# A change to a kernel

A Trainium2 kernel in raw Bass. Each change is traced through the code before it is run; then its result is given, and at the end why.

## The inputs

From the reference program:

~~~python
kernel_name = 'mk_conv_attn_hybrid_d4_conv_nchw512_r2_e3ce12'
~~~

The reference program's inputs, by name, type and shape:

~~~text
x: float32 [4, 256, 32, 32]
L0_conv_g_w: float32 [1, 256]
L0_conv_g_b: float32 [1]
L0_conv_theta_w: float32 [1, 256]
L0_conv_theta_b: float32 [1]
L0_conv_phi_w: float32 [1, 256]
L0_conv_phi_b: float32 [1]
L0_conv_w_w: float32 [256, 1]
L0_conv_w_b: float32 [256]
L0_conv_bn_gamma: float32 [256]
L0_conv_bn_beta: float32 [256]
L0_conv_bn_mean: float32 [256]
L0_conv_bn_var: float32 [256]
L0_conv_fc1_w: float32 [32, 256]
L0_conv_fc2_w: float32 [256, 32]
L1_conv_Wq: float32 [256, 256]
L1_conv_Wkv: float32 [512, 256]
L1_conv_Wo: float32 [256, 256]
L1_conv_bo: float32 [256]
L2_attn_ip_w: float32 [256, 256]
L2_attn_ip_b: float32 [256]
L2_attn_fw_ln_g: float32 [2, 256]
L2_attn_fw_ln_b: float32 [2, 256]
L2_attn_fw_slow_w: float32 [2, 776, 256]
L2_attn_fw_out_w: float32 [2, 256, 256]
L2_attn_ff_ln_g: float32 [256]
L2_attn_ff_ln_b: float32 [256]
L2_attn_ff_w1: float32 [1024, 256]
L2_attn_ff_b1: float32 [1024]
L2_attn_ff_w2: float32 [256, 1024]
L2_attn_ff_b2: float32 [256]
L2_ffn_input_patterns: float32 [1024, 256]
L2_ffn_process_input_weights: float32 [512, 1024]
L2_ffn_process_values: float32 [512, 128]
L2_ffn_output_input_weights: float32 [1024, 128]
L2_ffn_output_patterns: float32 [1024, 256]
L3_attn_w_qkv: float32 [256, 768]
L3_attn_conv_w: float32 [8, 8]
L3_attn_conv_b: float32 [8]
L3_attn_bn_gamma: float32 [8]
L3_attn_bn_beta: float32 [8]
L3_attn_w_out: float32 [256, 256]
L3_attn_b_out: float32 [256]
L3_ffn_w1: float32 [8, 256, 512]
L3_ffn_b1: float32 [8, 512]
L3_ffn_w2: float32 [8, 512, 256]
L3_ffn_b2: float32 [8, 256]
L3_ffn_wg: float32 [256, 8]
L3_ffn_bg: float32 [8]
~~~

## The kernel

This version passes the check below. Parts that the changes do not touch are left out, as marked.

~~~python
from contextlib import ExitStack
import concourse.bass as bass
from concourse import mybir
ALU = mybir.AluOpType
ACT = mybir.ActivationFunctionType
AX = mybir.AxisListType
F32 = mybir.dt.float32
P = 128
B, C, HW = 4, 256, 1024
T = B * HW
CH = C // P
GROUP = 512
# ... lines 13 to 15 left out
HEADS, DH = 8, 32
# ... lines 17 to 42 left out
class Core:
    def __init__(self, nc, ctx, d):
# ... lines 45 to 50 left out
        self.psum = ctx.enter_context(nc.psum_tensor("psum", [P, 8, 512], F32))
        self.bank = [self.psum[:, i, :] for i in range(8)]
    def sb(self, name, shape, ctx=None):
        return (ctx or self.ctx).enter_context(self.nc.sbuf_tensor(name, shape, F32))
# ... lines 55 to 64 left out
    def const(self, name, lo=0, hi=P):
        return self.K[lo:hi, CONST[name], :]
# ... lines 67 to 85 left out
def conv_stage(k):
# ... lines 87 to 89 left out
    with ExitStack() as ctx:
        sb = lambda n, s: k.sb(n, s, ctx)
# ... lines 92 to 98 left out
        TH = sb("c_TH", [P, HW])
# ... lines 100 to 108 left out
        mv = sb("c_mv", [P, CH, 2])
# ... lines 110 to 119 left out
        s_w, s_map, s_th, s_pool, s_fc1, s_hid, s_fc2, s_exp, s_gst, s_gavg, s_gvar, s_gsd, s_pg, s_img = (
            k.sem("s_c_" + n) for n in "w map th pool fc1 hid fc2 exp gst gavg gvar gsd pg img".split())
        s_var, s_std, s_vps, s_vm, s_ops, s_om, s_dch = (
            k.sem("s_c_" + n) for n in "var std vps vm ops om dch".split())
        bank = k.bank
        with nc.Block() as block:
# ... lines 126 to 171 left out
            def _(act):
# ... lines 173 to 175 left out
                with act.Fori(0, B) as b:
                    act.wait_ge(s_map, b + 1)
                    for n in range(2):
                        act.activation(G[:, 512 * n:512 * n + 512], bank[3 * n + 2][:, :], ACT.Identity,
                                       bias=rep_b[:, 2:3])
                        last = act.activation(TH[:, 512 * n:512 * n + 512], bank[3 * n][:, :], ACT.Identity,
                                              bias=rep_b[:, 0:1])
# ... lines 183 to 196 left out
            def _(dve):
# ... lines 198 to 210 left out
                with dve.Fori(0, B) as b:
                    own.clear()
                    dve.wait_ge(s_th, b + 1)
                    for n in range(2):
                        own.done(dve.scalar_tensor_tensor(J[:, 0:512], bank[3 * n + 1][:, :], rep_b[:, 1:2],
                                                          G[:, 512 * n:512 * n + 512], ALU.add, ALU.mult,
                                                          accum_out=dot[:, n:n + 1]))
                    own.done(dve.tensor_tensor(dot[:, 2:3], dot[:, 0:1], dot[:, 1:2], ALU.add))
                    own.done(dve.tensor_scalar(slope[:, :], inv[:, 2, :], dot[:, 2:3], None, ALU.mult))
                    for h in range(CH):
                        xs = X[:, h, bass.ds(b * HW, HW)]
                        own.done(dve.scalar_tensor_tensor(xs, TH[:, :], slope[:, h:h + 1], xs, ALU.mult, ALU.add,
                                                          accum_out=psum_x[:, h:h + 1]))
# ... lines 224 to 263 left out
                for b in range(B):
                    for h in range(CH):
                        xs = X[:, h, b * HW:(b + 1) * HW].rearrange("p (r w) -> p r w", r=32)
                        o = om[:, h, b, :].rearrange("p (r w) -> p r w", r=W).unsqueeze(3).broadcast_to([P, W, W, 2])
                        for r in range(2):
                            v = xs[:, 2 + r:30:2, 2:30].rearrange("p r (w c) -> p r w c", c=2)
                            last = dve.tensor_tensor(v, v, o, ALU.add)
# ... lines 271 to 273 left out
def norm_stage(k, name, src, dst, gain=None, shift=None):
    nc = k.nc
    SET = NG // 2
    with ExitStack() as ctx:
        sq = k.sb(f"{name}_sq", [P, SET, CH, GROUP], ctx)
# ... lines 279 to 281 left out
        s_eps, s_mean, s_cen, s_sq, s_msq, s_std, s_rstd, s_bc, s_out, s_shift = (
            k.sem(f"s_{name}_{n}") for n in "eps mean cen sq msq std rstd bc out shift".split())
        bank = k.bank
# ... lines 285 to 288 left out
        with nc.Block() as block:
# ... lines 290 to 293 left out
            def _(pe):
# ... lines 295 to 301 left out
                def squares(b):
                    pe.wait_ge(s_sq, SET * b + SET)
                    for h in range(CH):
                        for j in range(SET):
                            mm = pe.matmul(bank[2 + b][quarter(j), :], k.const("ones")[:, 0:32], sq[:, j, h, :],
                                           start=(h == 0), stop=(h == CH - 1))
                    mm.then_inc(s_msq, 1)
# ... lines 309 to 349 left out
            def _(dve):
# ... lines 351 to 356 left out
                def scale(g):
# ... lines 358 to 361 left out
                    else:
                        for h in range(CH):
                            to = at(dst, g)[:, h, :]
                            last = dve.scalar_tensor_tensor(to, to, k.vec(gain, h), wide(g), ALU.mult, ALU.mult)
# ... lines 366 to 378 left out
def dense_stage(k, name, w_dram, src, dst, bias=None, add=False):
# ... lines 380 to 382 left out
        s_w, s_mm, s_out = (k.sem(f"s_{name}_{n}") for n in "w mm out".split())
        bank = k.bank
# ... lines 385 to 417 left out
def ffn_stage(k, H, Y):
# ... lines 419 to 421 left out
    with ExitStack() as ctx:
# ... lines 423 to 426 left out
        s_w, s_up, s_relu, s_down, s_out = (k.sem(f"s_ff_{n}") for n in "w up relu down out".split())
        bank = k.bank
        with nc.Block() as block:
# ... lines 430 to 455 left out
            def _(act):
                act.wait_ge(s_w, 48)
                with act.Fori(0, NG // 2) as i:
                    for u in range(2):
                        for f in range(FT):
                            act.wait_ge(s_up, i * 2 * FT + u * FT + f + 1)
                            act.activation(hid[:, u, f, :], bank[f % 4][:, :], ACT.Relu,
                                           bias=b1[:, f:f + 1]).then_inc(s_relu, 1)
# ... lines 464 to 475 left out
def fast_weight_stage(k, layer, H):
# ... lines 477 to 479 left out
    LEN = TILE // B
    with ExitStack() as ctx:
        sb = lambda n, s: k.sb(f"{n_}_{n}", s, ctx)
# ... lines 483 to 506 left out
        bank, psum = k.bank, k.psum
# ... lines 508 to 511 left out
        tokens = lambda i: H[:, :, :].rearrange("p h (b n) -> p h b n", b=B)[:, :, :, bass.ds(i * LEN, LEN)]
# ... lines 513 to 525 left out
        with nc.Block() as block:
# ... lines 527 to 574 left out
            def _(pe):
# ... lines 576 to 596 left out
                def product(left, right):
# ... lines 598 to 601 left out
                    mm.then_inc(s_t, 1)
# ... lines 603 to 636 left out
                def new_state(half):
                    for c in (2 * half, 2 * half + 1):
                        for g in range(2):
                            for j in range(4):
                                at = 64 * half + 32 * g
                                mm = pe.matmul(bank[6 + c % 2][rows(j), 128 + at:160 + at],
                                               late[rows(c), 0, P * g + 32 * j:P * g + 32 * j + 32],
                                               U[rows(c), place(g, j), :], start=True, stop=True)
                    mm.then_inc(s_ui, 1)
                def body(i, new, inv, sol, rec):
# ... lines 647 to 650 left out
                    if sol:
# ... lines 652 to 655 left out
                        pe.sem_inc(s_go, 1)
                        solve(z3x, given, s_y)
                    if rec:
                        pe.wait_ge(s_ptc, r + 1)
                        pe.wait_ge(s_m, r + 1)
                        if since(i, 4):
                            pe.wait_ge(s_fin, r)
                        pe.sem_inc(s_go, 1)
# ... lines 664 to 669 left out
                    if inv:
# ... lines 671 to 673 left out
                        pe.sem_inc(s_go, 1)
                        product(l8, l8t)
                    if sol:
                        pe.wait_ge(s_nt, s + 1)
                        pe.wait_ge(s_r0, s + 1)
                        pe.sem_inc(s_go, 1)
                        solve(ntx, first, s_ap)
                    if rec:
                        pe.wait_ge(s_ra, r * 2 + 1)
                        pe.sem_inc(s_go, 1)
# ... lines 684 to 688 left out
                    if inv:
                        pe.wait_ge(s_l2, v + 1)
                        pe.sem_inc(s_go, 1)
                        product(z1, l2)
                    if sol:
                        pe.wait_ge(s_rk, s * 2 + 1)
                        pe.sem_inc(s_go, 1)
                        solve(ntx, later, s_ap)
                    if rec:
                        pe.wait_ge(s_u, r + 1)
                        pe.wait_ge(s_late, r * 16 + 16)
                        pe.sem_inc(s_go, 1)
                        read_state()
                    if inv:
                        pe.wait_ge(s_z, v * 2 + 1)
                        pe.sem_inc(s_go, 1)
                        product(z2, l2)
                    if rec:
                        pe.wait_ge(s_o, r + 1)
                        pe.wait_ge(s_in, r + 1)
# ... lines 709 to 721 stand in the diff
                            pe.wait_ge(s_qm, i)
                        turn()
                    if sol:
                        pe.wait_ge(s_rk, s * 2 + 2)
                        pe.sem_inc(s_go, 1)
                        solve(ntx, later, s_ap)
                    if inv:
                        pe.wait_ge(s_z, v * 2 + 2)
                        pe.wait_ge(s_lo, v + 1)
                        pe.sem_inc(s_go, 1)
                        product(z3, loff)
                    if new:
                        pe.wait_ge(s_trc, i + 1)
                        pe.sem_inc(s_go, 1)
# ... lines 736 to 739 left out
                    if new:
                        pe.wait_ge(s_ga, i + 1)
                        pe.sem_inc(s_go, 1)
# ... lines 743 to 746 left out
            def _(act):
                def spread(to, of, scale, sig, at=rows):
                    for c in range(4):
                        last = act.activation(to[rows(c), :, at(c)], of[rows(c), :, :], ACT.Copy, scale=scale)
                    last.then_inc(sig, 1)
                def body(i, new, inv, sol, rec):
                    v, s, r = i - 1, i - 2, i - 3
                    if sol:
# ... lines 755 to 757 left out
                        act.activation(r0[:, :, :, :].rearrange("p n y e -> p (n y e)"), bank[2], ACT.Copy).then_inc(s_r0, 1)
                    if inv:
                        act.wait_ge(s_qk, v + 1)
                        act.activation(held[:, :, :], rhs[:, :, :], ACT.Copy).then_inc(s_hold, 1)
                        act.wait_ge(s_t, v * 5 + 1)
                        act.activation(flat(l2[:, :, :]), bank[5][:, 0:C], ACT.Copy).then_inc(s_l2, 1)
                    if new:
# ... lines 765 to 767 left out
                        act.activation(eb[:, 0, :], bank[1][:, C:C + HEADS], ACT.Exp, scale=-1.0).then_inc(s_exp, 1)
                    if rec:
                        act.wait_ge(s_late, r * 16 + 16)
                        spread(intra, late[:, 2, :].rearrange("p (n t) -> p n t", t=DH), 1.0, s_in)
                    if inv:
                        act.wait_ge(s_t, v * 5 + 3)
                        act.activation(flat(tt[:, :, :]), bank[5][:, 0:C], ACT.Copy).then_inc(s_tt, 1)
                    if new:
                        act.wait_ge(s_tr, i + 1)
                        if since(i, 1):
                            act.wait_ge(s_gb, i)
                            act.wait_ge(s_oq, i * 16)
# ... lines 780 to 794 stand in the diff
                            act.wait_ge(s_ra, s * 2)
                        act.activation(pkt[:, :], bank[2][:, 0:C], ACT.Copy).then_inc(s_ptc, 1)
                    if inv:
                        act.wait_ge(s_t, v * 5 + 5)
                        if since(i, 2):
                            act.wait_ge(s_ap, v * 3)
                        spread(ntx, bank[5][:, 0:C].rearrange("p (h j) -> p h j", j=DH), -1.0, s_nt, pair)
                k.load_table(act, ACT.Exp)
                act.wait_ge(s_zero, 3)
                bodies(body, act)
                act.wait_ge(s_fin, NT)
            @block.vector
            def _(dve):
# ... lines 808 to 836 left out
                def lower(i):
# ... lines 838 to 847 left out
                    dve.sem_inc(s_bg, 1)
                    own.mark(dve.tensor_tensor(l8[:, :, :], bg[:, :, :], small(1, HEADS), ALU.mult))
                    own.done(dve.tensor_tensor(z1[:, :, :], small(2, HEADS), l8t[:, :, :], ALU.subtract))
                    dve.sem_inc(s_l8, 1)
                def causal(i):
# ... lines 853 to 857 left out
                    dve.sem_inc(s_qm, 1)
                def corrected(r):
                    dve.wait_ge(s_ra, r * 2 + 2)
                    dve.tensor_tensor(U[:, :, :].rearrange("p (b m) e -> p b (m e)", b=2),
                                      pu[:, :, :].rearrange("p (b m) e -> p b (m e)", b=2),
                                      psum[:, 6:8, 0:128], ALU.subtract).then_inc(s_u, 1)
                def state(r):
                    dve.wait_ge(s_ui, r * 2 + 2)
                    whole = M[:, :, :, :, :].rearrange("p b s g e -> p b (s g e)")
                    dve.tensor_tensor(whole, whole, psum[:, 6:8, 128:256], ALU.add).then_inc(s_m, 1)
# ... lines 868 to 871 left out
                def solved(s):
# ... lines 873 to 882 left out
                    dve.sem_inc(s_pu, 1)
                def factor(i, n, to, before):
                    dve.wait_ge(s_t, i * 5 + n)
                    dve.tensor_tensor(to[:, :, :], result, before[:, :, :], ALU.add).then_inc(s_z, 1)
                def body(i, new, inv, sol, rec):
# ... lines 888 to 895 left out
                    if rec:
                        corrected(r)
                    if new:
                        sums(i)
                    if inv:
                        factor(v, 2, z2, z1)
                    if new:
# ... lines 903 to 914 stand in the diff
                bodies(body, dve, own.clear)
@stage
def add_stage(k, name, dst, src):
    nc = k.nc
    s = k.sem(f"s_{name}_add")
    with nc.Block() as block:
        @block.vector
        def _(dve):
            for h in range(CH):
                dve.tensor_tensor(dst[:, h, :], dst[:, h, :], src[:, h, 0:T], ALU.add).then_inc(s, 1)
            dve.wait_ge(s, CH)
def fast_weight_layer(k, H):
# ... lines 927 to 939 left out
def pattern_stage(k, H, unsure):
    nc, d = k.nc, k.d
    FAR = 2.0 ** 100
    N_IN, N_PROC, N_OUT, D_PV = 1024, 512, 1024, 128
    LAYERS = ((N_IN, 128, 2), (N_PROC, 64, 2), (N_OUT, 128, 3))
# ... lines 945 to 953 left out
    with ExitStack() as ctx:
        sb = lambda n, s: k.sb(f"pt_{n}", s, ctx)
# ... lines 956 to 976 left out
        (s_w, s_num, s_a, s_g, s_k, s_t, s_tc, s_ag, s_agc, s_y, s_yc, s_cnt, s_begun, s_trial, s_top, s_ex,
         s_dch, s_pch) = (k.sem(f"s_pt_{n}") for n in (
             "w num a g k t tc ag agc y yc cnt begun trial top ex dch pch").split())
        bank, psum = k.bank, k.psum
# ... lines 981 to 1003 left out
        with nc.Block() as block:
# ... lines 1005 to 1053 left out
            def _(pe):
                def scores(s, u):
                    n = tile(s + 1, u)
                    b = 4 * u
                    if n_act(s - 1, u):
                        pe.wait_ge(s_g, n_act(s - 1, u))
                    for c in range(2):
                        for h in range(CH):
                            mm = pe.matmul(bank[b + c], H[:, h, TILE * n:TILE * n + TILE],
                                           w_in[:, h, 512 * c:512 * c + 512], start=(h == 0), stop=(h == CH - 1))
                    mm.then_inc(s_a, 1)
# ... lines 1065 to 1135 left out
            def _(act):
                def gelu(s, u):
# ... lines 1138 to 1142 left out
                    act.activation(acts[:, lane(j), u, 0:LAYERS[layer(j)][0]], src, ACT.Gelu,
                                   accum_out=total[:, lane(j), u:u + 1]).then_inc(s_g, 1)
# ... lines 1145 to 1152 left out
                def count(s, at):
# ... lines 1154 to 1161 left out
                    for u in range(2):
                        if n_count[j, c] > 1:
                            act.wait_ge(s_cnt, 2 * n_count[j, c] - 3 + u)
                        act.activation(signs[:, u, 0:n], acts[:, lane(j), u, 0:n], ACT.Sign,
                                       bias=tb[:, lane(j), u, 0:1],
                                       accum_out=tb[:, lane(j), u, 1:2]).then_inc(s_cnt, 1)
                def weights(s):
                    j = s - 2
                    if not real(j) or layer(j) != PROC:
                        return
                    for u in range(2):
                        act.wait_ge(s_top, n_top(j, u))
                        act.activation(ex[:, u, :], acts[:, lane(j), u, 0:N_PROC], ACT.Exp,
                                       bias=top[:, u:u + 1]).then_inc(s_ex, 1)
# ... lines 1176 to 1222 left out
            def _(dve):
# ... lines 1224 to 1231 left out
                def close(j):
                    n, keep, counts = LAYERS[layer(j)]
# ... lines 1234 to 1305 left out
def search_stage(k, H):
    nc, d = k.nc, k.d
    TAKEN = -(2.0 ** 100)
    N_IN, N_PROC, N_OUT, D_PV = 1024, 512, 1024, 128
    K_IN, K_PROC, K_OUT = 128, 64, 128
    with ExitStack() as ctx:
        sb = lambda n, s: k.sb(f"ps_{n}", s, ctx)
# ... lines 1313 to 1321 left out
        ex = sb("ex", [P, N_PROC]); tot = sb("tot", [P, 2])
# ... lines 1323 to 1326 left out
        bank, psum = k.bank, k.psum
        with nc.Block() as block:
# ... lines 1329 to 1334 left out
            def _(pool):
                with pool.Fori(0, NT) as i:
                    pool.wait_ge(s_a, i + 1)
                    pool.tensor_copy(stage[:, :, :], H[:, :, bass.ds(i * TILE, TILE)]).then_inc(s_staged, 1)
            @block.tensor
            def _(pe):
                pe.wait_ge(s_w, 80)
                k.credit(pe, s_a, 1)
                with pe.Fori(0, NT) as i:
                    pe.wait_ge(s_staged, i + 1)
                    pe.wait_ge(s_go, i + 1)
# ... lines 1346 to 1350 left out
                    pe.wait_ge(s_k, i + 1)
# ... lines 1352 to 1354 left out
                    mm.then_inc(s_t, 1)
# ... lines 1356 to 1385 left out
            def _(act):
                flat = lambda ap: ap.rearrange("p b n -> p (b n)")
                k.credit(act, s_go, 1)
                with act.Fori(0, NT) as i:
                    act.wait_ge(s_a, i + 2)
                    act.activation(acts[:, :], flat(psum[:, 0:2, :]), ACT.Gelu).then_inc(s_g, 1)
                    act.wait_ge(s_t, i + 1)
                    act.activation(flat(keptT[:, :, :]), flat(psum[:, 2:4, :]), ACT.Copy).then_inc(s_tc, 1)
# ... lines 1394 to 1396 left out
                    act.activation(ex[:, :], acts[:, 0:N_PROC], ACT.Exp, bias=top[:, 0:1]).then_inc(s_ex, 1)
                    act.wait_ge(s_tp, i + 1)
                    act.activation(flat(keptT[:, 0:4, :]), bank[5], ACT.Copy).then_inc(s_tpc, 1)
                    act.wait_ge(s_ag, i + 1)
                    act.activation(agg[:, :], bank[6][:, 0:TILE], ACT.Copy).then_inc(s_agc, 1)
                    act.wait_ge(s_o, i + 1)
                    act.activation(acts[:, :], flat(psum[:, 0:2, :]), ACT.Gelu).then_inc(s_go, 1)
                    act.wait_ge(s_to, i + 1)
                    act.activation(flat(keptT[:, :, :]), flat(psum[:, 2:4, :]), ACT.Copy).then_inc(s_toc, 1)
            @block.vector
            def _(dve):
# ... lines 1408 to 1416 left out
                with dve.Fori(0, NT) as i:
# ... lines 1418 to 1420 left out
                    dve.scalar_tensor_tensor(kept[:, :], left[:, :], TAKEN, acts[:, :], ALU.is_equal,
                                             ALU.mult).then_inc(s_k, 1)
# ... lines 1423 to 1425 left out
                    dve.wait_ge(s_ex, i + 1)
# ... lines 1427 to 1431 left out
                    dve.wait_ge(s_go, i + 2)
# ... lines 1433 to 1440 left out
def head_mixing_stage(k, H):
    nc, d = k.nc, k.d
    QT_, QB = 16, 128
    NQ = QB // QT_
    NB = HW // QB
    MT = HW // P
    NPAIR = HEADS // 2
    TI = NB * NQ
    SCALE = float(DH) ** -0.5
    with ExitStack() as ctx:
        sb = lambda n, s: k.sb(f"hm_{n}", s, ctx)
        w = sb("w", [P, CH, 2 * C])
        wq = sb("wq", [P, CH, NPAIR, P])
# ... lines 1454 to 1466 stand in the diff
        ssq = sb("ssq", [P, B * TI]); ssum = sb("ssum", [P, 1])
        cbcol = sb("cbcol", [P, 1])
        lane = sb("lane", [P, CH, P])
        sums = sb("sums", [P, 1])
# ... lines 1471 to 1480 stand in the diff
        with nc.Block() as block:
            @block.sync
            def _(sp):
                sp.dma_start(wq[:, :, :, :], d["hm_wq"]).then_inc(s_w, 16)
                sp.dma_start(w[:, :, :], d["hm_w"]).then_inc(s_w, 16)
                sp.dma_start(wcol[:, :], d["hm_wcol"]).then_inc(s_w, 16)
                sp.dma_start(wrow[:, :, :], d["hm_wrow"]).then_inc(s_w, 16)
# ... lines 1488 to 1493 stand in the diff
                    pool.wait_ge(s_s, b * TI + i + 1)
                    src = q[:, :, bass.ds(i * QT_, QT_)].unsqueeze(2).broadcast_to([P, NPAIR, 2, QT_])
                    pool.tensor_tensor(qd[:, u, :, :, :], src,
                                       qmask[:, :, :].unsqueeze(1).broadcast_to([P, NPAIR, 2, QT_]),
                                       ALU.mult).then_inc(s_qd, 1)
# ... lines 1499 to 1505 stand in the diff
                with pool.Fori(0, B) as b:
                    pool.wait_ge(s_v, b + 1)
                    pool.tensor_copy(hb[:, :, :], H[:, :, bass.ds(b * HW, HW)]).then_inc(s_hb, 1)
                    pool.wait_ge(s_q_act, b * 4 + 4)
# ... lines 1510 to 1521 stand in the diff
                k.credit(pe, s_v, 1)
                k.credit(pe, s_pv_ev, 2)
                k.credit(pe, s_cp, 1)
                with pe.Fori(0, B) as b:
                    def project():
                        pe.wait_ge(s_hb, b + 1)
                        pe.wait_ge(s_pv_ev, b * NB * 2 + 2)
                        for pr in range(NPAIR):
                            for n in range(2):
                                for h in range(CH):
                                    mm = pe.matmul(bank[2 * pr + n], wq[:, h, pr, :], hb[:, h, 512 * n:512 * n + 512],
                                                   start=(h == 0), stop=(h == CH - 1))
                                mm.then_inc(s_q, 1)
                        for pr in range(NPAIR):
                            if pr % 2 == 0:
                                pe.wait_ge(s_q_dve, b * 4 + pr // 2 + 1)
                            else:
                                pe.wait_ge(s_q_act, b * 4 + pr // 2 + 1)
# ... lines 1540 to 1543 left out
                            mm.then_inc(s_k, 1)
                        pe.wait_ge(s_q_act, b * 4 + 4)
                        pe.wait_ge(s_q_dve, b * 4 + 4)
                        for m in range(MT):
                            if m == MT - 1:
                                pe.wait_ge(s_k_ev, b * 4 + 4)
                                pe.wait_ge(s_qd, b * TI + 2)
# ... lines 1551 to 1554 left out
                        mm.then_inc(s_v, 1)
                    def value_sums():
                        pe.wait_ge(s_v_ev, b * 2 + 2)
                        for h in range(CH):
                            for m in range(MT):
                                mm = pe.matmul(bank[4][:, h:h + 1], v[:, m, P * h:P * h + P], k.const("one")[:, 0:1],
                                               start=(m == 0), stop=(m == MT - 1))
                        mm.then_inc(s_vs, 1)
                        pe.wait_ge(s_vs_ev, b + 1)
                    def scores(i, u):
                        for pr in range(NPAIR):
                            for c in range(2):
                                mm = pe.matmul(bank[2 * u + c][32 * pr:32 * pr + 32, :],
                                               qd[64 * c:64 * c + 64, u, pr, :, :].rearrange("p j n -> p (j n)"),
                                               kt[64 * c:64 * c + 64, pr, :], start=True, stop=True)
# ... lines 1570 to 1582 stand in the diff
                        if free:
                            pe.wait_ge(s_ac, b * TI + i)
                        for m in range(MT):
                            mm = pe.transpose(bank[6 + m // 4][:, P * (m % 4):P * (m % 4) + P],
                                              Aq[:, u, P * m:P * m + P], k.const("ident"))
                        mm.then_inc(s_t, 1)
                    def values(n):
                        pe.wait_ge(s_ac, b * TI + n * NQ + NQ)
                        for m in range(MT):
                            for o in range(CH):
# ... lines 1593 to 1604 stand in the diff
                            if t == 1 and not first:
                                values(n - 1)
# ... lines 1607 to 1613 stand in the diff
                                turn(i - 1, 0, free=not first)
                    project()
# ... lines 1616 to 1621 stand in the diff
                    block_of_queries(NB - 1, False, True)
                    turn(TI - 1, 1)
                    values(NB - 1)
                pe.wait_ge(s_run, B * TI + 1)
                pe.wait_ge(s_dch, 1)
                for h in range(CH):
                    pe.matmul(bank[0][:, h:h + 1], lane[:, h, :], ssum[:, :], start=True, stop=True)
                    mm = pe.matmul(bank[1][:, h:h + 1], lane[:, h, :], sums[:, :], start=True, stop=True)
                mm.then_inc(s_tot, 1)
            @block.scalar
            def _(act):
                k.load_table(act, ACT.Exp)
# ... lines 1634 to 1641 stand in the diff
                                       accum_out=ssq[:, bass.ds(b * TI + i, 1)]).then_inc(s_sq, 1)
                    def keep(i, u, fresh=False):
                        act.wait_ge(s_aq, b * TI + i + 1)
                        if not fresh:
                            act.wait_ge(s_t, b * TI + i - 1)
                            act.wait_ge(s_run, b * TI + i)
                            act.wait_ge(s_sq, b * TI + i - 1)
                        act.activation(Aq[:, u, :], flat2(psum[:, 4:6, :]), ACT.Copy).then_inc(s_cp, 1)
                    for pr in range(NPAIR):
                        act.wait_ge(s_q, b * 8 + 2 * pr + 2)
                        act.activation(q[:, pr, 512:HW], bank[2 * pr + 1], ACT.Copy, scale=SCALE).then_inc(s_q_act, 1)
                    for pr in range(NPAIR):
                        act.wait_ge(s_k, b * 4 + pr + 1)
                        act.activation(kt[:, pr, :], bank[pr], ACT.Copy).then_inc(s_k_ev, 1)
# ... lines 1656 to 1678 stand in the diff
            @block.vector
# ... lines 1680 to 1687 stand in the diff
                    def maxima(i, u):
                        dve.wait_ge(s_s, b * TI + i + 3)
# ... lines 1690 to 1697 stand in the diff
                        dve.tensor_scalar(plus[:, :], Aq[:, u, :], cbcol[:, :], sums[:, :],
# ... lines 1699 to 1721 stand in the diff
                            if not (first and t == 0):
                                evacuate(i - 1, (t - 1) % NQ)
                    for pr in range(NPAIR):
                        dve.wait_ge(s_q, b * 8 + 2 * pr + 1)
                        dve.tensor_scalar(q[:, pr, 0:512], bank[2 * pr], SCALE, None, ALU.mult).then_inc(s_q_dve, 1)
                    dve.wait_ge(s_v, b + 2)
                    for m in range(2):
                        dve.tensor_copy(v[:, 4 * m:4 * m + 4, :],
# ... lines 1730 to 1735 stand in the diff
                    inverse(0, 0)
                    block_of_queries(0, True, False)
                    with dve.Fori(1, NB - 1) as n:
                        block_of_queries(n, False, False)
                    block_of_queries(NB - 1, False, True)
                    running(TI - 1, 1)
                    evacuate(TI - 1, NQ - 1)
                    outputs(NB - 1)
                dve.wait_ge(s_sq, B * TI)
                dve.tensor_reduce(ssum[:, :], ssq[:, :], AX.X, ALU.add).then_inc(s_dch, 1)
                dve.wait_ge(s_tot, 1)
# ... lines 1747 to 1756 left out
                dve.tensor_scalar(st[:, 3, :], st[:, 2, :], EPS, None, ALU.add).then_inc(s_var, 1)
                dve.wait_ge(s_sd, 1)
# ... lines 1759 to 1770 left out
def expert_stage(k, H):
# ... lines 1772 to 1775 left out
    TPH = NT // NH
# ... lines 1777 to 1781 left out
    with ExitStack() as ctx:
        sb = lambda n, s: k.sb(f"ex_{n}", s, ctx)
# ... lines 1784 to 1787 left out
        before = sb("before", [P, P])
# ... lines 1789 to 1797 left out
        at = ctx.enter_context(nc.sbuf_tensor("ex_at", [P, 2, NT], U32))
# ... lines 1799 to 1811 left out
        bank = k.bank
# ... lines 1813 to 1817 left out
        with nc.Block() as block:
            @block.sync
            def _(sp):
# ... lines 1821 to 1824 left out
                for hh in range(NH):
                    sp.dma_start(rows_in[hh].rearrange("(n p) c -> p n c", p=P),
                                 zero[:, :].unsqueeze(1).broadcast_to([P, NS, C])).then_inc(s_zeroed, 16)
# ... lines 1828 to 1830 left out
                def load(hh, s, r):
                    sp.dma_start(xs[:, r, :], rows_in[hh][bass.ds(s * P, P), :]).then_inc(s_x[r], 16)
                def keep(hh, s, r):
                    sp.wait_ge(s_y, s + (2 + hh * NS))
                    sp.dma_start(rows_out[hh][bass.ds(s * P, P), :], ys[:, r, :]).then_inc(s_st[r], 16)
# ... lines 1836 to 1878 left out
            def _(pe):
# ... lines 1880 to 1887 left out
                def tokens(hh):
                    for i in range(TPH * hh, TPH * hh + TPH):
                        if i >= 4:
                            pe.wait_ge(s_ttc, i - 3)
                        for h in range(CH):
                            mm = pe.transpose(bank[i % 4][:, P * h:P * h + P], H[:, h, P * i:P * i + P], k.const("ident"))
                        mm.then_inc(s_tt, 1)
# ... lines 1895 to 1965 left out
            def _(act):
# ... lines 1967 to 1974 left out
                with act.Fori(0, S // 2) as j:
                    for u in range(2):
# ... lines 1977 to 1979 left out
                        for f in range(FT):
                            last = act.activation(ht[:, u, f, :], bank[4 + u][:, P * f:P * f + P], ACT.Relu,
                                                  bias=b1[:, bass.ds(e, 1), f])
                        last.then_inc(s_relu, 1)
            @block.vector
            def _(dve):
# ... lines 1986 to 1988 left out
                def route(hh):
                    mine = slice(TPH * hh, TPH * hh + TPH)
# ... lines 1991 to 2051 left out
                    dve.sem_inc(s_place, 1)
# ... lines 2053 to 2125 left out
def store_stage(k, out, src=None):
# ... lines 2127 to 2129 left out
    with nc.Block() as block:
        @block.sync
        def _(sp):
            for h in range(CH):
                sp.dma_start(out[:, P * h:P * h + P, :].rearrange("b p n -> p b n"),
                             src[:, h, :].rearrange("p (b n) -> p b n", b=B)).then_inc(s, 16)
            sp.wait_ge(s, 16 * CH)
def program(nc, d, out):
    with ExitStack() as ctx:
# ... lines 2139 to 2141 left out
        H = k.sb("H", [P, CH, T])
        fast_weight_layer(k, H)
        pattern_layer(k, H)
        norm_stage(k, "ln4", k.X, H)
        head_mixing_stage(k, H)
        dense_stage(k, "ho", k.d["hm_out"], H, k.X, bias="b_out", add=True)
        norm_stage(k, "ln5", k.X, H)
        expert_stage(k, H)
        store_stage(k, out)
def constants():
    import numpy as np
    i, j = np.arange(P)[:, None], np.arange(P)[None, :]
    same = lambda n: i // n == j // n
    m = {
# ... lines 2156 to 2162 stand in the diff
    eight = r // 8 == c // 8
    m["small"] = np.concatenate([eight & (r < c), eight & (r > c), r == c, r <= c], 1)
    m["off"] = np.concatenate([~eight & (r > c)] * 4, 1)
    return np.ascontiguousarray(np.stack([m[n].astype(np.float32) for n in CONST], 1))
def layout(inputs):
    import numpy as np
    a = {n: np.asarray(v) for n, v in inputs.items()}
    halves = lambda v: v.reshape(CH, P).T
    rows = lambda w: w.reshape(w.shape[0] // P, P, w.shape[1]).transpose(1, 0, 2)
    per_head = lambda v: np.repeat(v, DH)
# ... lines 2173 to 2202 left out
    start = np.zeros((3, 2, 6), np.float32)
    for row, (n, keep, slope) in enumerate(((1024, 128, 2.884), (512, 64, 2.884), (1024, 128, 3.3))):
        width = 400 / (0.3989 * 0.206 * n)
        middle = 2 * keep - 1 - n
        start[row, 0] = -np.array([slope, 0, slope - width, 0, slope + width, 0]) / n
        start[row, 1] = [0, 0, 0, middle + 800, 0, middle - 800]
    out["pt_start"] = np.repeat(start[None], P, 0)
    num = np.stack([np.arange(8), np.arange(8) + 0.5])
    out["pt_num"] = np.repeat(num[None].astype(np.float32), P, 0)
    out["pt_in"] = rows(a["L2_ffn_input_patterns"].T)
    out["pt_proc"] = rows(a["L2_ffn_process_input_weights"].T)
    out["pt_val"] = rows(a["L2_ffn_process_values"])
    out["pt_oi"] = a["L2_ffn_output_input_weights"].T
# ... lines 2216 to 2226 stand in the diff
    out["ex_w2"] = a["L3_ffn_w2"].reshape(8, 4, P, C).transpose(2, 0, 1, 3)
    out["ex_b1"] = a["L3_ffn_b1"].reshape(8, 4, P).transpose(2, 0, 1)
    out["ex_b2"] = np.repeat(a["L3_ffn_b2"][None], P, 0)
    out["ex_wg"] = rows(a["L3_ffn_wg"])
    out["ex_bg"] = np.repeat(a["L3_ffn_bg"][None], P, 0)
    num = np.concatenate([np.arange(16) * 128, np.arange(40)])
    out["ex_num"] = np.repeat(num[None].astype(np.float32), P, 0)
    out["ex_before"] = np.triu(np.ones((P, P), np.float32), 1)
    out["ff_b1"] = a["L2_attn_ff_b1"].reshape(-1, P).T
    return {n: np.ascontiguousarray(w) for n, w in out.items()}
# ... lines 2237 to 2248 left out
~~~

## The check

Each version is built for the chip and then run in the instruction-level simulator with its race detector on. The run must end, and the outputs must be finite and agree with the reference within bounds. A version can fail by a data race, a semaphore race, a deadlock, NaN or inf, wrong values, a read of memory that it has not written, or a refusal by the build. The simulator fills memory that was never written with NaN and refuses most reads of bytes that still belong to an earlier tile.

## Change 1, to the kernel above

~~~diff
--- before.py
+++ after.py
@@ -709,13 +709,14 @@
                         inside()
                         pe.sem_inc(s_go, 1)
                         new_state(0)
-                        pe.wait_ge(s_ui, r * 2 + 1)
-                        pe.sem_inc(s_go, 1)
-                        new_state(1)
                     if inv:
                         pe.wait_ge(s_tt, v + 1)
                         pe.sem_inc(s_go, 1)
                         product(tt, l2)
+                    if rec:
+                        pe.wait_ge(s_ui, r * 2 + 1)
+                        pe.sem_inc(s_go, 1)
+                        new_state(1)
                     if new:
                         pe.wait_ge(s_qk, i + 1)
                         if since(i, 1):
@@ -780,15 +781,15 @@
                         act.activation(tr[:, 0, :, :], bank[4][:, 0:C].rearrange("p (g t) -> p g t", g=2), ACT.Copy)
                         act.activation(tr[:, 1:3, :, :], bank[3][:, :].rearrange("p (y g t) -> p y g t", y=2, g=2),
                                        ACT.Copy).then_inc(s_trc, 1)
-                    if rec:
-                        act.wait_ge(s_m, r + 2)
-                        act.activation(tokens(r), bank[6][:, 256:512].rearrange("p (g b t) -> p g b t", g=2, b=B),
-                                       ACT.Copy).then_inc(s_fin, 1)
                     if inv:
                         act.wait_ge(s_z, v * 2 + 2)
                         if since(i, 2):
                             act.wait_ge(s_y, v)
                         spread(z3x, z3, 1.0, s_zx, pair)
+                    if rec:
+                        act.wait_ge(s_m, r + 2)
+                        act.activation(tokens(r), bank[6][:, 256:512].rearrange("p (g b t) -> p g b t", g=2, b=B),
+                                       ACT.Copy).then_inc(s_fin, 1)
                     if sol:
                         act.wait_ge(s_pt, s + 1)
                         if since(i, 3):
@@ -903,12 +904,12 @@
                         softmax(i)
                     if sol:
                         solution(s, 1)
-                    if rec:
-                        state(r)
                     if inv:
                         if since(i, 2):
                             dve.wait_ge(s_y, v)
                         factor(v, 4, z3, z2)
+                    if rec:
+                        state(r)
                     if sol:
                         solved(s)
                 dve.memset(M[:, :, :, :, :].rearrange("p b s g e -> p (b s g e)"), 0.0).then_inc(s_m, 1)
@@ -1454,13 +1455,14 @@
         wcol = sb("wcol", [P, HEADS])
         wrow = sb("wrow", [P, CH, HEADS])
         qmask = sb("qmask", [P, 2, QT_])
-        kron = sb("kron", [P, HEADS, QT_])
+        HQ, PITCH = QT_ // 2, HW + 4
+        kron = sb("kron", [P, HEADS, HQ])
         hb = sb("hb", [P, CH, HW])
         q = sb("q", [P, NPAIR, HW]); kt = sb("kt", [P, NPAIR, 512]); v = sb("v", [P, MT, C])
         qd = sb("qd", [P, 2, NPAIR, 2, QT_])
-        ex = sb("ex", [P, 2, HW])
-        nm = sb("nm", [P, 2]); rsum = sb("rsum", [P, 2]); rinv = sb("rinv", [P, 2])
-        mix = sb("mix", [P, 2, HEADS * QT_])
+        ex = sb("ex", [P, 2, PITCH]); sorted_ = sb("sorted", [P, 2, PITCH])
+        nm = sb("nm", [P, 2]); rinv = sb("rinv", [P, 2])
+        mix = sb("mix", [P, 2, HEADS * HQ])
         Aq = sb("Aq", [P, 2, HW])
         A = sb("A", [P, MT, HEADS, QB])
         junk = sb("junk", [P, HW])
@@ -1471,10 +1473,10 @@
         plus = sb("plus", [P, HW])
         vsum = sb("vsum", [P, B, CH])
         st = sb("st", [P, 8, CH]); toff = sb("toff", [P, CH, B])
-        names = ("w kron hb q q_act q_dve k k_ev v v_ev vs vs_ev qd s nm ex rinv mix aq cp sq run t ac pv pv_ev "
-                 "tot var sd dch pch").split()
-        (s_w, s_kron, s_hb, s_q, s_q_act, s_q_dve, s_k, s_k_ev, s_v, s_v_ev, s_vs, s_vs_ev, s_qd, s_s, s_nm, s_ex, s_rinv,
-         s_mix, s_aq, s_cp, s_sq, s_run, s_t, s_ac, s_pv, s_pv_ev, s_tot, s_var, s_sd, s_dch, s_pch) = (
+        names = ("w kron hb q q_act q_dve k k_ev v v_ev vs vs_ev qd s nm ex mv rinv mix aq cp sq run t ac pv pv_ev "
+                 "tot var sd go dch pch").split()
+        (s_w, s_kron, s_hb, s_q, s_q_act, s_q_dve, s_k, s_k_ev, s_v, s_v_ev, s_vs, s_vs_ev, s_qd, s_s, s_nm, s_ex, s_mv, s_rinv,
+         s_mix, s_aq, s_cp, s_sq, s_run, s_t, s_ac, s_pv, s_pv_ev, s_tot, s_var, s_sd, s_go, s_dch, s_pch) = (
              k.sem(f"s_hm_{n}") for n in names)
         bank, psum = k.bank, k.psum
         flat2 = lambda ap: ap.rearrange("p b n -> p (b n)")
@@ -1488,6 +1490,12 @@
                 sp.dma_start(qmask[:, :, :], d["hm_qmask"]).then_inc(s_w, 16)
                 sp.dma_start(cbcol[:, :], d["hm_cbcol"]).then_inc(s_w, 16)
                 sp.dma_start(lane[:, :, :], d["hm_lane"]).then_inc(s_w, 16)
+                with sp.Fori(0, B * TI // 2) as j:
+                    for u in range(2):
+                        sp.wait_ge(s_ex, j * 2 + u + 1)
+                        for r in range(2):
+                            sp.dma_start(sorted_[64 * r:64 * r + 64, u, 0:HW + 1], ex[r:P:2, u, 0:HW + 1]
+                                         ).then_inc(s_mv, 16)
             @block.gpsimd
             def _(pool):
                 def masked(b, i, u):
@@ -1499,7 +1507,7 @@
                 def weights(b, i, u):
                     pool.wait_ge(s_rinv, b * TI + i + 1)
                     pool.tensor_tensor(mix[:, u, :], kron[:, :, :].rearrange("p g n -> p (g n)"),
-                                       rinv[:, u:u + 1].broadcast_to([P, HEADS * QT_]), ALU.mult).then_inc(s_mix, 1)
+                                       rinv[:, u:u + 1].broadcast_to([P, HEADS * HQ]), ALU.mult).then_inc(s_mix, 1)
                 pool.wait_ge(s_w, 112)
                 pool.wait_ge(s_kron, 1)
                 k.credit(pool, s_s, 2)
@@ -1510,12 +1518,15 @@
                     pool.wait_ge(s_q_dve, b * 4 + 4)
                     masked(b, 0, 0)
                     masked(b, 1, 1)
-                    with pool.Fori(0, TI // 2 - 1) as j:
+                    masked(b, 2, 0)
+                    with pool.Fori(0, TI // 2 - 2) as j:
                         for u in range(2):
-                            masked(b, j * 2 + u + 2, u)
                             weights(b, j * 2 + u, u)
-                    for u in range(2):
-                        weights(b, TI - 2 + u, u)
+                            masked(b, j * 2 + u + 3, 1 - u)
+                    weights(b, TI - 4, 0)
+                    masked(b, TI - 1, 1)
+                    for i in range(TI - 3, TI):
+                        weights(b, i, i % 2)
             @block.tensor
             def _(pe):
                 pe.wait_ge(s_w, 112)
@@ -1570,13 +1581,16 @@
                         mm.then_inc(s_s, 1)
                     def mixed(i, u, more):
                         if more:
-                            pe.wait_ge(s_qd, b * TI + i + 3)
-                            pe.wait_ge(s_ex, b * TI + i + 1)
+                            pe.wait_ge(s_qd, b * TI + i + 4)
+                            pe.wait_ge(s_ex, b * TI + i + 2)
                         pe.wait_ge(s_mix, b * TI + i + 1)
                         pe.wait_ge(s_cp, b * TI + i + 1)
+                        pe.sem_inc(s_go, 1)
                         for c in range(2):
-                            mm = pe.matmul(bank[4 + c], mix[:, u, :], ex[:, u, 512 * c:512 * c + 512],
-                                           start=True, stop=True)
+                            for r in range(2):
+                                o = slice(64 * r, 64 * r + 64)
+                                mm = pe.matmul(bank[4 + r][64 * c:64 * c + 64, :], mix[o, u, :],
+                                               sorted_[o, u, 512 * c:512 * c + 512], start=True, stop=True)
                         mm.then_inc(s_aq, 1)
                     def turn(i, u, free=True):
                         pe.wait_ge(s_cp, b * TI + i + 2)
@@ -1593,12 +1607,12 @@
                                 for j in range(4):
                                     g = 4 * o + j
                                     mm = pe.matmul(bank[6 + o][32 * j:32 * j + 32, 0:QB], v[:, m, DH * g:DH * g + DH],
-                                                   A[:, m, g, :], start=(m == 0), stop=(m == MT - 1))
+                                                   A[:, 2 * (m % 4) + m // 4, g, :], start=(m == 0), stop=(m == MT - 1))
                         mm.then_inc(s_pv, 1)
                     def block_of_queries(n, first, last):
                         for t in range(NQ):
                             i = n * NQ + t
-                            more = not (last and t >= NQ - 2)
+                            more = not (last and t >= NQ - 3)
                             mixed(i, t % 2, more)
                             if t == 0 and not first:
                                 turn(i - 1, 1)
@@ -1607,7 +1621,7 @@
                             if t > 1:
                                 turn(i - 1, (t - 1) % 2)
                             if more:
-                                scores(i + 2, t % 2)
+                                scores(i + 3, (t + 1) % 2)
                             if t == 1:
                                 if not first:
                                     pe.wait_ge(s_pv_ev, b * NB * 2 + n * 2 + 2)
@@ -1616,6 +1630,9 @@
                     scores(0, 0)
                     scores(1, 1)
                     value_sums()
+                    pe.wait_ge(s_qd, b * TI + 3)
+                    pe.wait_ge(s_ex, b * TI + 1)
+                    scores(2, 0)
                     block_of_queries(0, True, False)
                     with pe.Fori(1, NB - 1) as n:
                         block_of_queries(n, False, False)
@@ -1634,8 +1651,8 @@
                 with act.Fori(0, B) as b:
                     def exponentials(i, u):
                         act.wait_ge(s_nm, b * TI + i + 1)
-                        act.activation(ex[:, u, :], flat2(psum[:, 2 * u:2 * u + 2, :]), ACT.Exp,
-                                       bias=nm[:, u:u + 1], accum_out=rsum[:, u:u + 1]).then_inc(s_ex, 1)
+                        act.activation(ex[:, u, 0:HW], flat2(psum[:, 2 * u:2 * u + 2, :]), ACT.Exp,
+                                       bias=nm[:, u:u + 1], accum_out=ex[:, u, HW:HW + 1]).then_inc(s_ex, 1)
                     def squares(i, u):
                         act.wait_ge(s_cp, b * TI + i + 2)
                         act.activation(junk[:, :], Aq[:, u, :], ACT.Square,
@@ -1656,23 +1673,19 @@
                     exponentials(0, 0)
                     exponentials(1, 1)
                     keep(0, 0, fresh=True)
+                    exponentials(2, 0)
                     squares(0, 0)
-                    act.wait_ge(s_aq, b * TI + 1)
-                    exponentials(2, 0)
                     keep(1, 1, fresh=True)
+                    exponentials(3, 1)
                     with act.Fori(1, TI // 2 - 1) as j:
                         for u in range(2):
                             i = j * 2 + u
                             squares(i - 1, 1 - u)
-                            act.wait_ge(s_aq, b * TI + i)
-                            exponentials(i + 1, 1 - u)
                             keep(i, u)
-                    squares(TI - 3, 1)
-                    act.wait_ge(s_aq, b * TI + TI - 2)
-                    exponentials(TI - 1, 1)
-                    keep(TI - 2, 0)
-                    squares(TI - 2, 0)
-                    keep(TI - 1, 1)
+                            exponentials(i + 2, u)
+                    for u in range(2):
+                        squares(TI - 3 + u, 1 - u)
+                        keep(TI - 2 + u, u)
                     squares(TI - 1, 1)
                 act.wait_ge(s_var, 1)
                 act.activation(st[:, 4, :], st[:, 3, :], ACT.Sqrt).then_inc(s_sd, 1)
@@ -1680,8 +1693,8 @@
             def _(dve):
                 own = Steps(dve, s_pch)
                 dve.wait_ge(s_w, 112)
-                dve.tensor_tensor(kron[:, :, :], k.const("mkron").rearrange("p (g n) -> p g n", g=HEADS),
-                                  wcol[:, :].unsqueeze(2).broadcast_to([P, HEADS, QT_]), ALU.mult).then_inc(s_kron, 1)
+                dve.tensor_tensor(kron[:, :, :], k.const("mkron")[:, 0:HEADS * HQ].rearrange("p (g n) -> p g n", g=HEADS),
+                                  wcol[:, :].unsqueeze(2).broadcast_to([P, HEADS, HQ]), ALU.mult).then_inc(s_kron, 1)
                 dve.memset(sums[:, :], 0.0).then_inc(s_run, 1)
                 dve.wait_ge(s_run, 1)
                 with dve.Fori(0, B) as b:
@@ -1690,8 +1703,8 @@
                         dve.tensor_reduce(nm[:, u:u + 1], flat2(psum[:, 2 * u:2 * u + 2, :]),
                                           AX.X, ALU.max, negate=True).then_inc(s_nm, 1)
                     def inverse(i, u):
-                        dve.wait_ge(s_ex, b * TI + i + 1)
-                        dve.reciprocal(rinv[:, u:u + 1], rsum[:, u:u + 1]).then_inc(s_rinv, 1)
+                        dve.wait_ge(s_mv, b * (TI * 32) + (i * 32 + 32))
+                        dve.reciprocal(rinv[:, u:u + 1], sorted_[:, u, HW:HW + 1]).then_inc(s_rinv, 1)
                     def running(i, u):
                         dve.wait_ge(s_cp, b * TI + i + 2)
                         dve.wait_ge(s_run, b * TI + i + 1)
@@ -1699,23 +1712,21 @@
                                           ALU.add, ALU.add, accum_out=sums[:, :]).then_inc(s_run, 1)
                     def evacuate(i, t):
                         dve.wait_ge(s_t, b * TI + i + 1)
-                        dve.tensor_copy(A[:, :, :, QT_ * t:QT_ * t + QT_],
-                                        flat2(psum[:, 6:8, :]).rearrange("p (m g n) -> p m g n", m=MT, g=HEADS)
-                                        ).then_inc(s_ac, 1)
+                        dve.tensor_copy(A[:, :, :, QT_ * t:QT_ * t + QT_].rearrange("p m g (r n) -> p r (m g) n", r=2),
+                                        psum[:, 6:8, :].rearrange("p r (a n) -> p r a n", n=HQ)).then_inc(s_ac, 1)
                     def outputs(n):
                         dve.wait_ge(s_pv, b * NB + n + 1)
                         for o in range(CH):
-                            dve.tensor_copy(H[:, o, bass.ds(b * HW + n * QB, QB)],
-                                            bank[6 + o][:, 0:QB]).then_inc(s_pv_ev, 1)
+                            dve.tensor_copy(H[:, o, bass.ds(b * HW + n * QB, QB)].rearrange("p (t n r) -> p t r n", n=HQ, r=2),
+                                            bank[6 + o][:, 0:QB].rearrange("p (t r n) -> p t r n", r=2, n=HQ)).then_inc(s_pv_ev, 1)
                     def block_of_queries(n, first, last):
                         for t in range(NQ):
                             i = n * NQ + t
-                            more = not (last and t == NQ - 1)
-                            if more:
-                                maxima(i + 1, (t + 1) % 2)
+                            if not (last and t >= NQ - 2):
+                                maxima(i + 2, t % 2)
                             if not (first and t == 0):
                                 running(i - 1, (t - 1) % 2)
-                            if more:
+                            if not (last and t == NQ - 1):
                                 inverse(i + 1, (t + 1) % 2)
                             if t == 1 and not first:
                                 outputs(n - 1)
@@ -1730,6 +1741,7 @@
                                         psum[:, 4 + 2 * m:6 + 2 * m, :].rearrange("p b (m c) -> p (b m) c", c=C)
                                         ).then_inc(s_v_ev, 1)
                     maxima(0, 0)
+                    maxima(1, 1)
                     dve.wait_ge(s_vs, b + 1)
                     dve.tensor_copy(vsum[:, bass.ds(b, 1), :].rearrange("p b h -> p (b h)"),
                                     bank[4][:, 0:CH]).then_inc(s_vs_ev, 1)
@@ -2156,7 +2168,7 @@
         "ident": i == j,
         "ones": np.full((P, P), 1.0 / C),
         "gn_avg": same(8) / 8.0,
-        "mkron": (i % 16) == (j % 16),
+        "mkron": (i % 8) == (j % 8),
         "one": np.ones((P, P)),
     }
     r, c = i % 32, np.arange(32)[None, :]
@@ -2216,11 +2228,11 @@
     out["pt_out"] = rows(a["L2_ffn_output_patterns"])
     out["hm_w"] = rows(a["L3_attn_w_qkv"][:, C:])
     out["hm_wq"] = np.repeat(rows(a["L3_attn_w_qkv"][:, :C]).reshape(P, CH, 4, 1, 64), 2, 3).reshape(P, CH, 4, P)
-    out["hm_wcol"] = np.repeat(a["L3_attn_conv_w"].T, P // HEADS, 0)
+    out["hm_wcol"] = np.tile(np.repeat(a["L3_attn_conv_w"].T, 8, 0), (2, 1))
     out["hm_wrow"] = np.repeat(a["L3_attn_conv_w"], DH, 0).reshape(CH, P, HEADS).transpose(1, 0, 2)
     out["hm_qmask"] = np.repeat((np.arange(P)[:, None, None] % 64 // DH == np.arange(2)[None, :, None]), 16, 2).astype(np.float32)
-    out["hm_cbcol"] = np.repeat(a["L3_attn_conv_b"], P // HEADS)[:, None]
-    mine = np.arange(P)[:, None, None] // 16 == np.arange(CH)[None, :, None] * 4 + np.arange(P)[None, None, :] // DH
+    out["hm_cbcol"] = np.tile(np.repeat(a["L3_attn_conv_b"], 8), 2)[:, None]
+    mine = np.arange(P)[:, None, None] // 8 % 8 == np.arange(CH)[None, :, None] * 4 + np.arange(P)[None, None, :] // DH
     out["hm_lane"] = mine.astype(np.float32)
     out["hm_out"] = rows(a["L3_attn_w_out"])
     out["ex_w1"] = a["L3_ffn_w1"].reshape(8, CH, P, 512).transpose(2, 0, 1, 3)
~~~

### Trace

1. Hunks in order.
- Fast-weight PE: `new_state(1)` moves behind `product(tt, l2)`.
- Fast-weight ACT: the `tokens(r)` copy from bank 6 moves behind `spread(z3x, ...)`.
- Fast-weight DVE: `state(r)` moves behind `factor(v, 4, z3, z2)`.
- Head mixing buffers: `kron` and `mix` shrink to 8 queries a head, `ex` gets pitch 1028, `sorted_` is new, `rsum` goes.
- Semaphores `s_mv` and `s_go` are new.
- SP: a loop of two DMAs a tile from `ex` to `sorted_`, each adding 16 to `s_mv`.
- Pool: `masked` runs three tiles ahead.
- PE: `mixed` becomes four 64x64 matmuls into banks 4 and 5; `values` reads `A` through a permuted index; scores run three ahead.
- ACT: the row sum goes to `ex[:, u, 1024]`; exponentials run two ahead.
- DVE: `inverse` waits on `s_mv`; `evacuate` and `outputs` permute; maxima run two ahead.
- Constants: `mkron`, `hm_wcol`, `hm_cbcol` and `lane` follow the new order.

2. Fast weights: can the moved pieces wait on each other in a ring? PE runs `new_state(0)`, then waits `s_tt` at v+1, which ACT gives after the third product, already issued. `product(tt, l2)` then feeds DVE's `factor(v, 4, ...)`, now first. PE goes on to `new_state(1)` after `s_ui` at 2r+1, and `state(r)` waits for 2r+2. ACT waits `s_z` at 2v+2 (given by the factor), then `s_m` at r+2 (given by `state`). Each wait looks at something issued earlier by its owner, so no ring appears in the printed lines. The half-to-half wait in banks 6 and 7 is kept: c=0 and c=2 share bank 6 from different row tiles, and `pe.wait_ge(s_ui, r * 2 + 1)` still stands between them. ACT's bank 6 read still follows DVE's read through `s_m`.

3. Head mixing, row order. Scores place head h and query n at partition 16h+n. With n = 2m+r, `ex[r:P:2, ...]` sends partition 16h+2m+r to 64r+8h+m. `hm_wcol` there is indexed by p % 64 // 8 = h, and `mkron` with i % 8 picks m. These agree.

4. `mixed` takes rows `o` = 64r..64r+63 and writes `bank[4 + r][64 * c:64 * c + 64, :]`. The two row tiles go to different banks, 4 and 5, so the row-tile collision that the Trainium skill describes on its PSUM page does not arise; the two column tiles share a bank on different quadrants. With `start=True` each clears only its own quadrants. Output partition is 64c+8g+m, column is the key inside half c, bank is parity r.

5. After the transposes, bank 6+r holds column 128·mq + 64c + 8g + m. `evacuate` reads a = 16·mq + 8c + g, hence A index 2·mq + c. `values` uses `2 * (m % 4) + m // 4`, which for key tile m = 4c+mq is the same. The query column is 16t+8r+n, and `outputs` maps it to 16t+2n+r. `hm_cbcol` and `lane` use p // 8 % 8 = g. The values close.

6. Unwritten bytes? ACT writes `ex` columns 0 to 1023 and, by `accum_out=ex[:, u, HW:HW + 1]`, column 1024. The DMA copies `0:HW + 1`, and `inverse` reads column 1024 of `sorted_`. The padding is never read. Space: the growth is near 7.5 KiB; H and X (64 KiB) plus the head-mixing buffers (about 115 KiB) leave room below 208 KiB, as far as the printed shapes go.

7. Progress: `masked(b, 2, 0)` waits `s_s` at 3, which with two credits is scores(0). PE's scores(2) waits `s_qd` at 3 and `s_ex` at 1. `mixed(0)` waits `s_qd` at 4, given by masked(3) after weights(0) and scores(1). At the end `more` is false from tile TI-3, matching the last masked(TI-1). DVE's `maxima(i + 2)` needs scores(i+2), issued after mixed(i-1), whose inverse came two trips before. No deadlock.

8. Slot reuse: exponentials(2,0) overwrites `ex[:, 0, :]`, read by tile 0's DMAs. ACT's keep(0) comes first and waits for mixed(0), which waits for `s_mix`, which follows `s_rinv`, which follows `s_mv`. That chain is only as good as what `s_mv` at 32 proves.

9. What does it prove? SP for j=0: `sp.wait_ge(s_ex, j * 2 + u + 1)` at 1, two DMAs of tile 0 with +16 each; then `s_ex` at 2, two DMAs of tile 1, with +16 each on the same `s_mv`. Is there anything that holds tile 1's DMAs until tile 0's have landed? SP never waits on `s_mv`. The value `s_ex` = 2 comes from `exponentials(1, 1)`, which ACT issues directly after `exponentials(0, 0)`; it needs only `s_nm` at 2. DVE gives that from `maxima(1, 1)`, which it runs before `inverse(0, 0)`. PE's scores(1) needs none of the DMAs either. So four DMAs can be in flight together.

10. DVE's `inverse(0, 0)` waits `s_mv` at 32. Possible increments are 16+16 of tile 0 and 16+16 of tile 1. The Trainium skill's DMA page says completion is not FIFO per issuing engine and that two in-flight DMAs sharing one semaphore let a wait pass before the earlier one has landed; it asks for one semaphore per in-flight slot. Nothing in the printed lines orders them, so the wait at 32 can be met by a mix.

11. A middle trip: for tile i, ACT runs exponentials(i+2) right after keep(i), which needs only mixed(i). The inverse of i+1 may still be outstanding, so the DMAs of i+1 and i+2 overlap again, and `inverse(i + 1)` waits 32(i+2) on the shared count. The pattern recurs throughout; the total, 256·32 = 8192, matches at the end. The neighbouring code uses `s_x[r]` and `s_st[r]`, one per slot, for its repeated DMAs; `s_mv` is a single name.

12. Weighing: the fast-weight reorder, values, space and progress close. What remains is `s_mv`, shared by two slots' DMAs with partial waits on it. The `sorted_` and `ex` reuse hazards both follow from that same wait. The wait met by different increments should be reported first, at tile 0 or 1 of head mixing; the residual doubt is whether the detector takes one queue's DMAs as ordered. The forecast is a semaphore race.

Verdict before the run: it fails with a semaphore race (chance of passing: 12 in 100).

### Result

The version failed with a semaphore race.

~~~text
SemaphoreRace: DVE (I-17125) waits for semaphore $116 s_hm_mv >= 32, which can be met by SP (I-15653) (incremented it to 16), SP (I-15654) (incremented it to 32) and also by SP (I-15658) (incremented it to 48), SP (I-15659) (incremented it to 64): on hardware the wait may pass after either.
~~~

## Trying a fix

Steps 9 and 10 found it: DVE's `s_hm_mv` wait at 32 may count SP's I-15658 and I-15659 instead of I-15653 and I-15654. A repair needs a separate count per slot; slot reuse already follows `inverse`, so separate semaphores preserve both the overlap and the sorted copy.

~~~diff
--- before.py
+++ after.py
@@ -1474,9 +1474,10 @@
         vsum = sb("vsum", [P, B, CH])
         st = sb("st", [P, 8, CH]); toff = sb("toff", [P, CH, B])
-        names = ("w kron hb q q_act q_dve k k_ev v v_ev vs vs_ev qd s nm ex mv rinv mix aq cp sq run t ac pv pv_ev "
+        names = ("w kron hb q q_act q_dve k k_ev v v_ev vs vs_ev qd s nm ex rinv mix aq cp sq run t ac pv pv_ev "
                  "tot var sd go dch pch").split()
-        (s_w, s_kron, s_hb, s_q, s_q_act, s_q_dve, s_k, s_k_ev, s_v, s_v_ev, s_vs, s_vs_ev, s_qd, s_s, s_nm, s_ex, s_mv, s_rinv,
+        (s_w, s_kron, s_hb, s_q, s_q_act, s_q_dve, s_k, s_k_ev, s_v, s_v_ev, s_vs, s_vs_ev, s_qd, s_s, s_nm, s_ex, s_rinv,
          s_mix, s_aq, s_cp, s_sq, s_run, s_t, s_ac, s_pv, s_pv_ev, s_tot, s_var, s_sd, s_go, s_dch, s_pch) = (
              k.sem(f"s_hm_{n}") for n in names)
+        s_mv = [k.sem(f"s_hm_mv{u}") for u in range(2)]
         bank, psum = k.bank, k.psum
         flat2 = lambda ap: ap.rearrange("p b n -> p (b n)")
@@ -1496,5 +1497,5 @@
                         for r in range(2):
                             sp.dma_start(sorted_[64 * r:64 * r + 64, u, 0:HW + 1], ex[r:P:2, u, 0:HW + 1]
-                                         ).then_inc(s_mv, 16)
+                                         ).then_inc(s_mv[u], 16)
             @block.gpsimd
             def _(pool):
@@ -1704,5 +1705,5 @@
                                           AX.X, ALU.max, negate=True).then_inc(s_nm, 1)
                     def inverse(i, u):
-                        dve.wait_ge(s_mv, b * (TI * 32) + (i * 32 + 32))
+                        dve.wait_ge(s_mv[u], b * (TI * 16) + (i * 16 + (32 - 16 * u)))
                         dve.reciprocal(rinv[:, u:u + 1], sorted_[:, u, HW:HW + 1]).then_inc(s_rinv, 1)
                     def running(i, u):
~~~

Tile i waits for 16·(i − u) + 32 in its slot, plus 1024 per batch. Tile i+2's DMAs follow `exponentials(i + 2)`, `keep(i)`, `mixed(i)`, `weights(i)` and `inverse(i)`, so their increments come after the earlier wait. One more semaphore is needed, and parity must match u, which holds because NQ and TI are even. A second fault in the reordered pieces, hidden so far, remains the larger doubt. Chance of passing: 84 in 100.

The patched version passed the check.

The run confirms that one semaphore per slot passes the check; the patched version was not run on a chip. The patch cures the fault: each wait now counts its own slot's DMAs alone. It adds no wait, and keeps two tiles' DMAs free to overlap, at the price of one more semaphore. A separate count per slot is not the only possible repair, as the try has it: a wait by SP for the full count before it issues the next tile's DMAs would also order them, but would give up that overlap. The fast-weight hunks passed only together with the rest, so no run tested them alone.

## Why change 1 failed

The deciding rule is on the Trainium skill's DMA page: two DMAs in flight on one semaphore let a wait pass before the earlier has landed. Before the change no DMA stood here: `inverse` waited for ACT's `s_ex` and read `rsum` directly.

A chip can be harmed (not run): DVE and then PE could read stale `sorted_`.

The trace in hindsight. The forecast was right. Steps 9 and 10 decided it, and they hold. Step 11 is loose where it says that `keep(i)` needs only `mixed(i)`: it also waits on `s_t`, `s_run` and `s_sq`, and `exponentials(i + 2)` waits on `s_nm`, but none of these needs `inverse(i + 1)`. Its overlap of tiles i+1 and i+2 holds, and so does its total of 8192. The result settles the doubt in step 12: here the detector does not take the increments of one queue's DMAs on `s_mv` as ordered. Step 2 and the space sum in step 6 rest partly on left-out lines. The trace named no separate second fault, and the slot reuse that it tied to `s_mv` is closed in the patched version.

To carry over. When a change adds DMAs for alternating buffer slots, check whether a later slot's DMAs can be issued before the wait on an earlier slot's count. If they can, and nothing makes their issuer wait for the earlier slot's full count first, a partial count on one shared semaphore does not prove that the earlier data landed, even from one queue.
